# A change to a kernel

A Trainium2 kernel in Tile for eight cores. Each change is traced through the code before it is run; then its result is given, and at the end why.

## The inputs

From the reference program:

~~~python
kernel_name = 'mk_adaln_ffn_d2_seqx_r4_bd82c9'
~~~

The reference program's inputs, by name, type and shape, before any split over the cores:

~~~text
x: bfloat16 [64, 64, 1024]
cond_128: bfloat16 [64, 128]
fside_S_0: bfloat16 [64]
L0_cond_weight: bfloat16 [64, 16, 9]
L0_cond_c_weight: bfloat16 [64, 128]
L0_ffn_W_base: bfloat16 [1024, 1024]
L0_ffn_b_base: bfloat16 [1024]
L0_ffn_W_router: bfloat16 [8, 1024]
L0_ffn_lora_A: bfloat16 [8, 16, 1024]
L0_ffn_lora_B: bfloat16 [8, 1024, 16]
L1_cond_W0: bfloat16 [128, 128]
L1_cond_b0: bfloat16 [128]
L1_cond_W1: bfloat16 [128, 128]
L1_cond_b1: bfloat16 [128]
L1_cond_W2: bfloat16 [128, 8]
L1_cond_b2: bfloat16 [8]
L1_cond_weight: bfloat16 [8, 64, 64, 1]
L1_cond_bias_k: bfloat16 [8, 64]
L1_ffn_W_base: bfloat16 [1024, 1024]
L1_ffn_b_base: bfloat16 [1024]
L1_ffn_W_gate: bfloat16 [8, 1024]
L1_ffn_W_thr: bfloat16 [1024]
L1_ffn_b_thr: bfloat16 [1]
L1_ffn_A_w: bfloat16 [8, 16, 1024]
L1_ffn_B_w: bfloat16 [8, 1024, 16]
~~~

## The kernel

This version passes the check below.

~~~python
from concourse import mybir
import concourse.bass as bass
from contextlib import ExitStack
from concourse.libnrt import PhysicalAddress, get_dma_mask_from_physical, logical_to_physical_core_id
BF = mybir.dt.bfloat16
F32 = mybir.dt.float32
ALU = mybir.AluOpType
ACTF = mybir.ActivationFunctionType
AX = mybir.AxisListType
ALL = ("core_a", "core_b", "hbm")
P = 128
NS = 8
C = 64
L = 1024
KB = 8
XW = 1032
NA = 17
ND0 = KB * NA + L + P
CUT0 = [0, KB * NA + 2 * P, KB * NA + 5 * P, ND0]
PA = 652
PB = 640
GO = 140
BIG = 3.0e38
CHUNKS = [(q, h * 512, 512) for q in range(2) for h in range(2)] + [(2, 0, 512), (2, 512, 256), (2, 768, 256)]
CHUNKS += [(3, h * 256, 256) for h in range(4)]
def input_shard_spec():
    return {
        "x": (ALL, None, None),
        "cond_128": (ALL, None),
        "L0_ffn_W_base": (ALL, None),
        "L0_ffn_W_router": (ALL, None),
        "L0_ffn_lora_A": (ALL, None, None),
        "L0_ffn_lora_B": (None, ALL, None),
        "L1_ffn_W_base": (None, ALL),
        "L1_ffn_W_gate": (None, ALL),
        "L1_ffn_W_thr": (ALL,),
        "L1_ffn_A_w": (None, None, ALL),
        "L1_ffn_B_w": (None, ALL, None),
    }
def kernel(tc, ins, outs):
    nc = tc.nc
    out = outs[0]
    groups = [list(range(8))]
    x = ins["x"]
    with (
        tc.sbuf_pool(name="const", bufs=1) as cp,
        tc.sbuf_pool(name="small", bufs=4) as sp,
        tc.psum_pool(name="pm", bufs=6) as pm,
        tc.psum_pool(name="ph", bufs=1) as ph,
        tc.psum_pool(name="pt", bufs=1) as pt,
        ExitStack() as stack,
    ):
        w0 = [cp.tile([P, 8, b - a], BF, name=f"w0_{a}") for a, b in zip(CUT0, CUT0[1:])]
        wta = cp.tile([P, KB, PA], BF, name="wta")
        wtb = cp.tile([P, KB, PB], BF, name="wtb")
        land = [cp.tile([P, 8, n], BF, name=f"land{i}") for i, (_, _, n) in enumerate(CHUNKS)]
        nch = len(CHUNKS)
        cc = stack.enter_context(tc.collective(
            replica_groups=groups, shared_outs=[*(t[:] for t in w0 + [wta, wtb] + land)], sems=nch + 5,
        ))
        order = stack.enter_context(tc.manual_schedule())
        xx = [cp.tile([P, 2, XW], BF, name=f"xx{q}") for q in range(4)]
        xr = cp.tile([P, 4, L], BF, name="xr")
        def pad(q):
            nc.vector.memset(xx[q][:, :, 0:4], 0.0)
            nc.vector.memset(xx[q][:, :, 1026:XW], 0.0)
        pad(0)
        zero = cp.tile([P, 256], BF, name="zero")
        nc.vector.memset(zero[:], 0.0)
        junk = cp.tile([P, 1], F32, name="junk")
        nc.scalar.activation(junk[:], zero[:, 0:1], ACTF.Gelu)
        def warm(n):
            pw = ph.tile([P, 512], F32, name="h")
            for _ in range(n):
                nc.tensor.matmul(pw[:, 0:256], lhsT=zero[:, 0:P], rhs=zero[:], start=True, stop=True)
        warm(7)
        pad(1)
        ident = cp.tile([P, P], BF, name="ident")
        nc.gpsimd.memset(ident[:], 1.0)
        nc.gpsimd.affine_select(
            out=ident[:], in_=ident[:], compare_op=ALU.is_equal, fill=0.0, base=0,
            pattern=[[-1, P]], channel_multiplier=1,
        )
        ones = cp.tile([1, P], BF, name="ones")
        nc.vector.memset(ones[:], 1.0)
        kmask = cp.tile([P, 8], BF, name="kmask")
        def build_kmask():
            nc.gpsimd.memset(kmask[:], 1.0)
            nc.gpsimd.affine_select(
                out=kmask[:], in_=kmask[:], compare_op=ALU.is_ge, fill=0.0, base=0,
                pattern=[[-8, 8]], channel_multiplier=1,
            )
            nc.gpsimd.affine_select(
                out=kmask[:], in_=kmask[:], compare_op=ALU.is_ge, fill=0.0, base=7,
                pattern=[[8, 8]], channel_multiplier=-1,
            )
        def load_x(eng, q, z):
            eng.dma_start(
                out=xx[q][z:P:2, :, 4 - z:4 - z + L], in_=x[2 * q:2 * q + 2].rearrange("n c l -> c n l")
            )
        def load_r(q):
            nc.sync.dma_start(out=xr[:, q, :], in_=x[2 * q:2 * q + 2].rearrange("n c l -> (n c) l"))
        cwn = cp.tile([C, 16, 9], BF, name="cwn")
        wn0 = cp.tile([P, L], BF, name="wn0")
        an0 = cp.tile([NA, L], BF, name="an0")
        wn1 = cp.tile([P, 8, P], BF, name="wn1")
        an1 = cp.tile([P, P], BF, name="an1")
        rn1 = cp.tile([9, P], BF, name="rn1")
        bn = [cp.tile([P, 8, 16], BF, name=f"bn{i}") for i in range(2)]
        condn = cp.tile([NS, P], BF, name="condn")
        ccwn = cp.tile([C, P], BF, name="ccwn")
        fsb = cp.tile([P, C], BF, name="fsb")
        wc0 = cp.tile([P, P], BF, name="wc0")
        wc1 = cp.tile([P, P], BF, name="wc1")
        wc2 = cp.tile([P, 8], BF, name="wc2")
        bc0 = cp.tile([P, 1], BF, name="bc0")
        bc1 = cp.tile([P, 1], BF, name="bc1")
        b2b = cp.tile([P, 8], BF, name="b2b")
        wk = cp.tile([P, 4, C], BF, name="wk")
        bk = cp.tile([P, C], BF, name="bk")
        nc.vector.memset(bk[:], 0.0)
        bth = cp.tile([P, 1], BF, name="bth")
        brow = cp.tile([1, 2, L], BF, name="brow")
        bb = [cp.tile([P, L], BF, name=f"bb{i}") for i in range(2)]
        nc.sync.dma_start(out=wn0[:], in_=ins["L0_ffn_W_base"][:, :])
        nc.scalar.dma_start(out=an0[0:16, :], in_=ins["L0_ffn_lora_A"].rearrange("e r d -> (e r) d"))
        nc.sync.dma_start(out=an0[16:17, :], in_=ins["L0_ffn_W_router"][:, :])
        nc.scalar.dma_start(out=cwn[:], in_=ins["L0_cond_weight"][:, :, :])
        load_x(nc.sync, 0, 0)
        load_x(nc.scalar, 0, 1)
        load_x(nc.sync, 1, 0)
        load_x(nc.scalar, 1, 1)
        nc.sync.dma_start(out=bn[0][:], in_=ins["L0_ffn_lora_B"].rearrange("e o r -> o e r"))
        nc.gpsimd.dma_start(out=condn[:], in_=ins["cond_128"][:, :])
        nc.gpsimd.dma_start(out=ccwn[:], in_=ins["L0_cond_c_weight"][:, :])
        nc.gpsimd.dma_start(out=fsb[:], in_=ins["fside_S_0"][:].partition_broadcast(P))
        def gather(j, dst, src):
            sem = cc.sems[nch + j]
            inc = cc.remote_dma_broadcast_einops(dst[:], src, remote_sem=sem, repeat="R p f -> S p R f")
            cc.wait_inc(sem, inc, acquire=[dst[:]])
        pay0 = cp.tile([P, ND0], BF, name="pay0")
        pay1 = cp.tile([P, PA + PB], BF, name="pay1")
        nc.vector.memset(pay1[:, P + 9:GO], 0.0)
        def gather0(j):
            gather(j, w0[j], pay0[:, CUT0[j]:CUT0[j + 1]])
        def strided(t, kb):
            o = kb // 4 * 512 + 3 - kb % 4
            return t[:, o:o + 509:4]
        def shard_w0(kbs, copy):
            tw = pm.tile([P, 8, P], BF, name="mm")
            n = len(kbs)
            for j, kb in enumerate(kbs):
                nc.tensor.transpose(tw[:, j, :], strided(wn0, kb), ident[:])
            o = KB * NA + kbs[0] * P
            copy(pay0[:, o:o + n * P], tw[:, 0:n, :].rearrange("p a b -> p (a b)"))
        def shard_a0():
            ta = pt.tile([P, KB, NA + 1], BF, name="t")
            for kb in range(KB):
                nc.tensor.transpose(ta[:, kb, 0:NA], strided(an0, kb), ident[0:NA, 0:NA])
            nc.vector.tensor_copy(pay0[:, 0:KB * NA].rearrange("p (k a) -> p k a", a=NA), ta[:, :, 0:NA])
        def shard_b(i, dst):
            tb = pt.tile([P, P], BF, name="t")
            nc.tensor.transpose(tb[:], bn[i][:].rearrange("o e r -> o (e r)"), ident[:])
            nc.vector.tensor_copy(dst, tb[:])
        def shard_w1():
            tw = pm.tile([P, 8, P], BF, name="mm")
            for b in range(8):
                nc.tensor.transpose(tw[:, b, :], wn1[:, b, :], ident[:])
            for h in range(2):
                c = GO + 512 * h
                dst = pay1[:, c:c + 512].rearrange("d (p b) -> d b p", b=8)
                nc.scalar.copy(dst, tw[:, :, 64 * h:64 * h + 64])
        def shard_a1():
            ta = pt.tile([P, P + 16], BF, name="t")
            nc.tensor.transpose(ta[:, 0:P], an1[:], ident[:])
            nc.tensor.transpose(ta[:, P:P + 9], rn1[:], ident[0:9, 0:9])
            nc.vector.tensor_copy(pay1[:, 0:P + 9], ta[:, 0:P + 9])
        cwd = cp.tile([C, 10, 16, 2], BF, name="cwd")
        nc.vector.memset(cwd[:], 0.0)
        cw = cp.tile([P, 14, 16], BF, name="cw")
        nc.vector.memset(cw[:], 0.0)
        shard_w0([0, 1], nc.vector.tensor_copy)
        shard_a0()
        shard_w0([2, 3, 4], nc.scalar.copy)
        shard_w0([5, 6, 7], nc.scalar.copy)
        gather0(0)
        tct = pt.tile([P, 80], BF, name="t")
        nc.tensor.transpose(tct[:, 0:8], condn[:], ident[0:8, 0:8])
        nc.tensor.transpose(tct[:, 8:72], ccwn[:], ident[0:C, 0:C])
        ct = cp.tile([P, 72], BF, name="ct")
        nc.vector.tensor_copy(ct[:], tct[:, 0:72])
        condT, ccwT = ct[:, 0:8], ct[:, 8:72]
        for z in range(2):
            nc.vector.tensor_copy(cwd[:, 1 - z:10 - z, :, z], cwn[:].rearrange("c i k -> c k i"))
        gather0(1)
        warm(2)
        tcw = ph.tile([P, 10, 16], F32, name="h")
        for a in range(10):
            for g in range(4):
                nc.tensor.matmul(
                    tcw[32 * g:32 * g + 32, a, :], lhsT=cwd[:, a].rearrange("c i z -> c (i z)"),
                    rhs=ident[0:C, 16 * g:16 * g + 16], start=True, stop=True,
                )
        nc.vector.tensor_copy(cw[:, 2:12, :], tcw[:])
        sbc = cp.tile([P, NS * C], F32, name="sbc")
        ps = ph.tile([P, NS, C], F32, name="h")
        for n in range(NS):
            nc.tensor.matmul(ps[:, n, :], lhsT=ct[:, n:n + 1].to_broadcast([P, P]), rhs=ccwT, start=True, stop=True)
        nc.vector.tensor_tensor(
            sbc[:].rearrange("p (n c) -> p n c", c=C), ps[:], fsb[:].unsqueeze(1).to_broadcast([P, NS, C]), op=ALU.add
        )
        y0 = [cp.tile([P, KB, P], BF, name=f"y0_{q}") for q in range(4)]
        def conv(q):
            pcv = [pm.tile([P, 2, 2, C], F32, name="mm") for _ in range(4)]
            for s in range(2):
                for h in range(2):
                    for m in range(6):
                        o = 512 * h + 2 * m
                        for g in range(4):
                            r = slice(32 * g, 32 * g + 32)
                            nc.tensor.matmul(
                                pcv[g][:, s, h, :], lhsT=xx[q][r, s, o:o + 509:4],
                                rhs=cw[r, 2 * m:2 * m + 4, :].rearrange("p f c -> p (f c)"),
                                start=(m == 0), stop=(m == 5),
                            )
            bias = sbc[:, q * P:(q + 1) * P].rearrange("p (s g c) -> p s g c", s=2, g=4)
            dst = y0[q][:].rearrange("p k (s g c) -> p s k g c", s=2, g=4)
            for g in range(4):
                nc.vector.tensor_tensor(
                    dst[:, :, :, g, :], pcv[g][:].rearrange("p s h (f c) -> p s (h f) c", c=16),
                    bias[:, :, g, :].unsqueeze(2).to_broadcast([P, 2, KB, 16]), op=ALU.add,
                )
        conv(0)
        nc.gpsimd.dma_start(out=brow[:, 0, :], in_=ins["L0_ffn_b_base"][:].rearrange("(a l) -> a l", a=1))
        nc.gpsimd.dma_start(out=wc0[:], in_=ins["L1_cond_W0"][:, :])
        nc.gpsimd.dma_start(out=bc0[:], in_=ins["L1_cond_b0"][:].rearrange("(p a) -> p a", a=1))
        def gather_p2():
            shard_b(0, pay0[:, ND0 - P:ND0])
            gather0(2)
        def later_loads():
            pad(2)
            pad(3)
            load_r(0)
            load_x(nc.sync, 2, 0)
            load_x(nc.sync, 2, 1)
            nc.sync.dma_start(out=wn1[:], in_=ins["L1_ffn_W_base"].rearrange("(p b) d -> p b d", b=8))
            load_r(1)
            nc.sync.dma_start(out=an1[:], in_=ins["L1_ffn_A_w"].rearrange("e r d -> (e r) d"))
            nc.sync.dma_start(out=rn1[0:8, :], in_=ins["L1_ffn_W_gate"][:, :])
            nc.sync.dma_start(out=rn1[8:9, :], in_=ins["L1_ffn_W_thr"][:].rearrange("(a c) -> a c", a=1))
            nc.sync.dma_start(out=bn[1][:], in_=ins["L1_ffn_B_w"].rearrange("e o r -> o e r"))
            load_x(nc.sync, 3, 0)
            load_x(nc.sync, 3, 1)
            load_r(2)
            load_r(3)
            nc.gpsimd.dma_start(out=wc1[:], in_=ins["L1_cond_W1"][:, :])
            nc.gpsimd.dma_start(out=bc1[:], in_=ins["L1_cond_b1"][:].rearrange("(p a) -> p a", a=1))
            nc.gpsimd.dma_start(out=wc2[:], in_=ins["L1_cond_W2"][:, :])
            nc.gpsimd.dma_start(out=b2b[:], in_=ins["L1_cond_b2"][:].partition_broadcast(P))
            nc.gpsimd.dma_start(
                out=wk[:], in_=ins["L1_cond_weight"].rearrange("(a k) o i z -> (k o) a (i z)", k=2)
            )
            nc.gpsimd.dma_start(out=bk[0:8, :], in_=ins["L1_cond_bias_k"][:, :])
            nc.gpsimd.dma_start(out=bth[:], in_=ins["L1_ffn_b_thr"][:].partition_broadcast(P))
            nc.gpsimd.dma_start(out=brow[:, 1, :], in_=ins["L1_ffn_b_base"][:].rearrange("(a l) -> a l", a=1))
            build_kmask()
        def spread_bias(i):
            for h in range(0, L, 512):
                pb = pm.tile([P, 512], F32, name="mm")
                nc.tensor.matmul(pb[:], lhsT=ones[:], rhs=brow[:, i, h:h + 512], start=True, stop=True)
                nc.scalar.copy(bb[i][:, h:h + 512], pb[:])
        def residual(eng, q):
            eng.tensor_tensor(xr[:, q, :], xr[:, q, :], bb[0][:], op=ALU.add)
        h1 = cp.tile([P, 8], BF, name="h1")
        h2 = cp.tile([P, 8], BF, name="h2")
        wkd = cp.tile([P, 4, 2, C], BF, name="wkd")
        wkT = cp.tile([P, 8, C], BF, name="wkT")
        lg = cp.tile([P, 8, 8], F32, name="lg")
        lmx = cp.tile([P, 8], F32, name="lmx")
        lsm = cp.tile([P, 8], F32, name="lsm")
        att = cp.tile([P, 8, 8], F32, name="att")
        attb = cp.tile([P, P], BF, name="attb")
        attP = cp.tile([P, 4, 8], F32, name="attP")
        nbth = cp.tile([P, 1], F32, name="nbth")
        krep = cp.tile([P, 16, 8], BF, name="krep")
        bkn = cp.tile([P, C], BF, name="bkn")
        bkd = cp.tile([P, NS, C], BF, name="bkd")
        def hidden(w, b, src, dst):
            pz = ph.tile([P, 8], F32, name="h")
            nc.tensor.matmul(pz[:], lhsT=w[:], rhs=src, start=True, stop=True)
            nc.scalar.activation(dst[:], pz[:], ACTF.Gelu, bias=b[:])
        def att_logits():
            p3 = ph.tile([P, 8, 8], F32, name="h")
            for n in range(NS):
                nc.tensor.matmul(
                    p3[:, n, :], lhsT=h2[:, n:n + 1].to_broadcast([P, P]), rhs=wc2[:], start=True, stop=True
                )
            nc.vector.tensor_tensor(lg[:], p3[:], b2b[:].unsqueeze(1).to_broadcast([P, 8, 8]), op=ALU.add)
            nc.vector.reduce_max(lmx[:], lg[:], axis=AX.X)
            nc.vector.tensor_tensor(lg[:], lg[:], lmx[:].unsqueeze(2).to_broadcast([P, 8, 8]), op=ALU.subtract)
            nc.scalar.activation(lg[:], lg[:], ACTF.Exp)
            nc.vector.tensor_copy(wkd[:], wk[:].unsqueeze(2).to_broadcast([P, 4, 2, C]))
            nc.vector.reduce_sum(lsm[:], lg[:], axis=AX.X)
            nc.vector.reciprocal(lsm[:], lsm[:])
            nc.vector.tensor_tensor(att[:], lg[:], lsm[:].unsqueeze(2).to_broadcast([P, 8, 8]), op=ALU.mult)
            nc.vector.memset(attb[:, C:P], 0.0)
            nc.vector.tensor_copy(attb[:, 0:C], att[:].rearrange("p n k -> p (n k)"))
            av = att[:].rearrange("p (q s) k -> p q s k", s=2)
            nc.vector.tensor_copy(attP[0:C], av[0:C, :, 0, :])
            nc.vector.tensor_copy(attP[C:P], av[C:P, :, 1, :])
            nc.vector.tensor_scalar(nbth[:], bth[:], -1.0, None, op0=ALU.mult)
            nc.gpsimd.tensor_copy(krep[:], ident[:, 0:8].unsqueeze(1).to_broadcast([P, 16, 8]))
        def att_weights():
            twk = pt.tile([P, 4, 2, C], BF, name="t")
            for a in range(4):
                nc.tensor.transpose(
                    twk[:, a].rearrange("p k o -> p (k o)"), wkd[:, a].rearrange("p d i -> p (d i)"), ident[:]
                )
            nc.scalar.copy(wkT[:], twk[:].rearrange("p a k o -> p (a k) o"))
            pbk = ph.tile([P, C], F32, name="h")
            nc.tensor.matmul(
                pbk[:], lhsT=krep[:].rearrange("p n k -> p (n k)"), rhs=bk[:], start=True, stop=True
            )
            nc.scalar.copy(bkn[:], pbk[:])
            nc.gpsimd.tensor_tensor(
                bkd[:], bkn[:].unsqueeze(1).to_broadcast([P, NS, C]),
                kmask[:].unsqueeze(2).to_broadcast([P, NS, C]), op=ALU.mult,
            )
        aggb = cp.tile([P, NS * C], F32, name="aggb")
        attT = cp.tile([P, P], BF, name="attT")
        def aggb_1():
            tat = pt.tile([P, P], BF, name="t")
            nc.tensor.transpose(tat[:], attb[:], ident[:])
            nc.scalar.copy(attT[:], tat[:])
        def aggb_2():
            pab = pm.tile([P, NS * C], F32, name="mm")
            nc.tensor.matmul(pab[:], lhsT=attT[:], rhs=bkd[:].rearrange("p n o -> p (n o)"), start=True, stop=True)
            nc.scalar.copy(aggb[:], pab[:])
        prod = cp.tile([P, 4, C, 8], F32, name="prod")
        aggw = cp.tile([P, 4, C], F32, name="aggw")
        aggd = cp.tile([P, 4, 2, C], BF, name="aggd")
        def agg_prod(eng, q):
            eng.tensor_tensor(
                prod[:, q], wkT[:].rearrange("p k o -> p o k"),
                attP[:, q].unsqueeze(1).to_broadcast([P, C, 8]), op=ALU.mult,
            )
        def agg_sum(q):
            nc.vector.reduce_sum(aggw[:, q], prod[:, q], axis=AX.X)
            nc.vector.tensor_copy(aggd[0:C, q, 0, :], aggw[0:C, q])
            nc.vector.tensor_copy(aggd[C:P, q, 1, :], aggw[C:P, q])
        zf8 = cp.tile([P, 8], F32, name="zf8")
        nc.vector.memset(zf8[:], 0.0)
        def lora_a(layer, yt):
            hp = ph.tile([P, P + 16], F32, name="h")
            for kb in range(KB):
                if layer == 0:
                    o, w = hp[:, 0:P + 8].rearrange("p (e a) -> p e a", a=NA), w0[0][:, :, kb * NA:(kb + 1) * NA]
                else:
                    o, w = hp[:, 0:P + 9], wta[:, kb, 0:P + 9]
                nc.tensor.matmul(o, lhsT=yt[:, kb, :], rhs=w, start=(kb == 0), stop=(kb == KB - 1))
            return hp
        def gates(layer, hp, between=lambda: None):
            ex = sp.tile([P, 8], F32, name="ex")
            w = sp.tile([P, 8], F32, name="w")
            ws = sp.tile([P, 1], F32, name="ws")
            nmx = sp.tile([P, 1], F32, name="nmx")
            if layer == 0:
                hv = hp[:, 0:P + 8].rearrange("p (e a) -> p e a", a=NA)
                lt, hv = hv[:, :, 16], hv[:, :, 0:16]
            else:
                lt, hv = hp[:, P:P + 8], hp[:, 0:P].rearrange("p (e r) -> p e r", r=16)
            if layer == 0:
                m8 = sp.tile([P, 8], F32, name="m8")
                nc.vector.max(m8[:], lt)
                nc.vector.tensor_scalar(nmx[:], m8[:, 0:1], -1.0, None, op0=ALU.mult)
                nc.scalar.activation(ex[:], lt, ACTF.Exp, bias=nmx[:])
                nc.vector.memset(m8[:, 2:8], BIG)
                mr = sp.tile([P, 8], F32, name="mr")
                nc.vector.match_replace(mr[:], m8[:], lt, BIG)
                nc.vector.scalar_tensor_tensor(
                    w[:], mr[:], BIG, ex[:], op0=ALU.is_ge, op1=ALU.mult, accum_out=ws[:]
                )
            else:
                es = sp.tile([P, 1], F32, name="es")
                ez = sp.tile([P, 1], F32, name="ez")
                nc.scalar.activation(ez[:], hp[:, P + 8:P + 9], ACTF.Exp, bias=nbth[:], scale=-1.0)
                nc.vector.reduce_max(nmx[:], lt, axis=AX.X, negate=True)
                nc.scalar.activation(ex[:], lt, ACTF.Exp, bias=nmx[:], accum_out=es[:])
                nc.vector.tensor_scalar(ez[:], ez[:], 1.0, 8.0, op0=ALU.add, op1=ALU.mult)
                nc.vector.reciprocal(ez[:], ez[:])
                between()
                nc.vector.tensor_tensor(es[:], es[:], ez[:], op=ALU.mult)
                nc.vector.scalar_tensor_tensor(
                    w[:], ex[:], es[:], zf8[:], op0=ALU.subtract, op1=ALU.max, accum_out=ws[:]
                )
                nc.vector.scalar_tensor_tensor(ws[:], ws[:], 0.0, ws[:], op0=ALU.is_equal, op1=ALU.add)
            rs = sp.tile([P, 1], F32, name="rs")
            nc.vector.reciprocal(rs[:], ws[:])
            hw = sp.tile([P, 8, 16], BF, name="hw")
            nc.vector.scalar_tensor_tensor(
                hw[:], hv, rs[:],
                w[:].unsqueeze(2).to_broadcast([P, 8, 16]), op0=ALU.mult, op1=ALU.mult,
            )
            return hw
        class Ffn:
            def __init__(self, layer, yt, pieces, evict):
                self.layer, self.yt, self.pieces, self.evict = layer, yt, pieces, evict
                self.accs = {}
            def down(self):
                self.hp = lora_a(self.layer, self.yt)
            def gate(self, *between):
                self.hw = gates(self.layer, self.hp, *between)
            def base(self, i, lo=0, hi=KB):
                c0, n = self.pieces[i]
                if lo == 0:
                    self.accs[i] = pm.tile([P, 512], F32, name="mm")
                acc = self.accs[i][:, 0:n]
                if self.layer == 0:
                    acc = acc.rearrange("p (r o) -> p r o", o=P)
                for kb in range(lo, hi):
                    if self.layer == 0:
                        j = 0 if kb < 2 else 1 if kb < 5 else 2
                        o = KB * NA + kb * P - CUT0[j]
                        w = w0[j][:, c0 // P:(c0 + n) // P, o:o + P]
                    else:
                        w = wta[:, kb, GO + c0:GO + c0 + n] if c0 < 512 else wtb[:, kb, c0 - 512:c0 - 512 + n]
                    nc.tensor.matmul(acc, lhsT=self.yt[:, kb, :], rhs=w, start=(kb == 0), stop=False)
            def turn(self):
                ht = pt.tile([P, P], BF, name="t")
                nc.tensor.transpose(ht[:], self.hw[:].rearrange("p e r -> p (e r)"), ident[:])
                self.hT = sp.tile([P, P], BF, name="hT")
                nc.scalar.mul(self.hT[:], ht[:], 2.0)
            def finish(self, i, evicts=None):
                c0, n = self.pieces[i]
                acc = self.accs[i][:, 0:n]
                b = w0[2][:, c0 // P:(c0 + n) // P, 3 * P:4 * P] if self.layer == 0 else wtb[:, c0 // P:(c0 + n) // P, 512:PB]
                nc.tensor.matmul(
                    acc.rearrange("p (r o) -> p r o", o=P), lhsT=self.hT[:], rhs=b, start=False, stop=True
                )
                for d, m in evicts or [(0, n)]:
                    self.evict(acc[:, d:d + m], c0 + d, m)
                return acc, c0
        x1 = [cp.tile([P, L], BF, name=f"x1_{q}") for q in range(4)]
        x1b = [cp.tile([P, L], BF, name=f"x1b_{q}") for q in range(4)]
        def layer0(q):
            def evict(acc, c0, n):
                nc.vector.tensor_tensor(x1[q][:, c0:c0 + n], acc, xr[:, q, c0:c0 + n], op=ALU.add)
            return Ffn(0, y0[q], [(0, 512), (512, 512)], evict)
        def add_b1(eng, q, lo=0, hi=L):
            eng.tensor_tensor(x1b[q][:, lo:hi], x1[q][:, lo:hi], bb[1][:, lo:hi], op=ALU.add)
        def mix(q, lo=0, hi=KB, n=4):
            for k0 in range(lo, hi, n):
                pcv = pm.tile([P, 4, P], F32, name="mm")
                for b in range(n):
                    nc.tensor.matmul(
                        pcv[:, b, :], lhsT=x1[q][:, (k0 + b) * P:(k0 + b + 1) * P],
                        rhs=aggd[:, q].rearrange("p d o -> p (d o)"), start=True, stop=True,
                    )
                nc.vector.tensor_tensor(
                    y0[q][:, k0:k0 + n, :], pcv[:, 0:n, :],
                    aggb[:, q * P:(q + 1) * P].unsqueeze(1).to_broadcast([P, n, P]), op=ALU.add,
                )
        def layer1(q):
            def evict(acc, c0, n):
                for i, (cq, d0, m) in enumerate(CHUNKS):
                    if cq == q and c0 <= d0 < c0 + n:
                        nc.vector.tensor_tensor(
                            land[i][:, 0, :], acc[:, d0 - c0:d0 - c0 + m], x1b[q][:, d0:d0 + m], op=ALU.add
                        )
            pieces = [(0, 512), (512, 512)], [(0, 512), (512, 256), (768, 256)], [(c, 256) for c in range(0, L, 256)]
            return Ffn(1, y0[q], pieces[max(0, q - 1)], evict)
        f0 = [layer0(q) for q in range(4)]
        f1 = [layer1(q) for q in range(4)]
        nc.vector.memset(aggd[:], 0.0)
        def first(f, mixed=None, extra=()):
            f.base(0, 0, 6)
            if mixed is not None:
                mix(mixed)
            for e in extra:
                e()
            f.base(0, 6, 8)
        def second(f, nxt=None):
            f.base(1, 0, 2)
            f.turn()
            f.base(1, 2, 4)
            f.finish(0)
            if nxt:
                nxt.down()
                nxt.gate()
            f.base(1, 4, 8)
            f.finish(1)
        fa, fb = f0[0], f0[1]
        warm(6)
        fa.down()
        fa.base(0, 0, 2)
        fa.base(1, 0, 2)
        fa.gate()
        conv(1)
        gather_p2()
        later_loads()
        fa.base(0, 2, 5)
        fa.turn()
        fa.base(1, 2, 5)
        fb.down()
        fb.base(0, 0, 2)
        fb.base(1, 0, 2)
        fb.gate()
        spread_bias(0)
        fb.base(0, 2, 5)
        fb.turn()
        fb.base(1, 2, 5)
        residual(nc.vector, 0)
        fa.base(0, 5, 8)
        fa.finish(0)
        fa.base(1, 5, 8)
        fa.finish(1)
        conv(2)
        residual(nc.vector, 1)
        fb.base(0, 5, 8)
        fb.finish(0)
        fb.base(1, 5, 8)
        shard_w1()
        shard_a1()
        gather(3, wta, pay1[:, 0:PA])
        fb.finish(1)
        f0[2].down()
        f0[2].gate()
        hidden(wc0, bc0, condT, h1)
        f0[2].base(0, 0, 4)
        shard_b(1, pay1[:, PA + 512:PA + PB])
        gather(4, wtb, pay1[:, PA:PA + PB])
        hidden(wc1, bc1, h1[:], h2)
        residual(nc.gpsimd, 2)
        f0[2].base(0, 4, 8)
        f0[2].turn()
        f0[2].base(1, 0, 4)
        conv(3)
        att_logits()
        f0[2].finish(0)
        f0[3].down()
        f0[3].gate()
        f0[2].base(1, 4, 8)
        att_weights()
        spread_bias(1)
        for q in range(4):
            agg_prod(nc.gpsimd, q)
        f0[2].finish(1)
        f0[3].base(0, 0, 6)
        residual(nc.vector, 3)
        aggb_1()
        agg_sum(0)
        f0[3].base(0, 6, 8)
        f0[3].turn()
        f0[3].base(1, 0, 2)
        aggb_2()
        f0[3].base(1, 2, 4)
        f0[3].finish(0)
        mix(0)
        f0[3].base(1, 4, 6)
        f1[0].down()
        f1[0].gate()
        f0[3].base(1, 6, 8)
        f0[3].finish(1)
        add_b1(nc.gpsimd, 0)
        add_b1(nc.gpsimd, 1)
        agg_sum(1)
        first(f1[0], 1, [lambda: agg_sum(2)])
        second(f1[0], f1[1])
        first(f1[1], 2, [lambda: add_b1(nc.vector, 2)])
        agg_sum(3)
        second(f1[1], f1[2])
        first(f1[2], 3, [lambda: add_b1(nc.vector, 3)])
        f1[2].turn()
        f1[2].base(1, 0, 4)
        f1[2].finish(0)
        f1[3].down()
        f1[3].gate()
        f1[2].base(1, 4, 8)
        f1[2].finish(1)
        f1[2].base(2)
        f1[2].finish(2)
        f1[3].base(0)
        f1[3].turn()
        f1[3].base(1, 0, 4)
        f1[3].finish(0)
        f1[3].base(1, 4, 8)
        f1[3].finish(1)
        for i in (2, 3):
            f1[3].base(i)
            f1[3].finish(i)
        outv = out.rearrange("(R q s) c l -> q (s c) R l", q=4, s=2)
        def phys(rank, arm):
            chip = arm.logical - arm.logical % 8
            return logical_to_physical_core_id(chip + rank, arm.node_id_4, trn_type="TRN2")
        for arm in tc.SwitchCoreId([mybir.EngineType.Pool, mybir.EngineType.SP], n=256):
            me = arm.logical % 8
            root = phys(0, arm)
            if me == 0:
                cc.wait_entry_barrier(synchronizes=[land[0][:]])
                total = sum(get_dma_mask_from_physical(phys(r, arm), root).bit_count() for r in range(1, 8))
                for i, (q, c0, n) in enumerate(CHUNKS):
                    cc.wait_inc(cc.sems[i], total, acquire=[land[i][:]])
                    nc.sync.dma_start(out=outv[q, :, :, c0:c0 + n], in_=land[i][:])
            else:
                to = PhysicalAddress.from_phys(root, node_id=arm.node_id_4)
                mask = get_dma_mask_from_physical(phys(me, arm), root)
                for i in range(nch):
                    cc.remote_dma(
                        land[i][:, me, :], land[i][:, 0, :], remote_sem=cc.sems[i],
                        pid=to.pnc, routing_id=to.rid, dma_engine_mask=mask,
                    )
~~~

## The check

Each version is built for the chip and then run in the instruction-level simulator with its race detector on. The run must end, and the outputs must be finite and agree with the reference within bounds. A version can fail by a data race, a semaphore race, a deadlock, NaN or inf, wrong values, a read of memory that it has not written, or a refusal by the build. The simulator fills memory that was never written with NaN and refuses most reads of bytes that still belong to an earlier tile. Tile gives a tile its slot at its first write; tiles of one tag take their slots in the order in which the code first writes them, while other ready work may be reordered; a deadlock over slots is found when the kernel is built.

## Change 1, to the kernel above

~~~diff
--- before.py
+++ after.py
@@ -68,12 +68,12 @@
         zero = cp.tile([P, 256], BF, name="zero")
         nc.vector.memset(zero[:], 0.0)
         junk = cp.tile([P, 1], F32, name="junk")
-        nc.scalar.activation(junk[:], zero[:, 0:1], ACTF.Gelu)
+        nc.scalar.activation(junk[:], zero[:, 0:1], ACTF.Exp)
         def warm(n):
             pw = ph.tile([P, 512], F32, name="h")
             for _ in range(n):
                 nc.tensor.matmul(pw[:, 0:256], lhsT=zero[:, 0:P], rhs=zero[:], start=True, stop=True)
-        warm(7)
+        warm(10)
         pad(1)
         ident = cp.tile([P, P], BF, name="ident")
         nc.gpsimd.memset(ident[:], 1.0)
@@ -123,13 +123,12 @@
         brow = cp.tile([1, 2, L], BF, name="brow")
         bb = [cp.tile([P, L], BF, name=f"bb{i}") for i in range(2)]
         nc.sync.dma_start(out=wn0[:], in_=ins["L0_ffn_W_base"][:, :])
-        nc.scalar.dma_start(out=an0[0:16, :], in_=ins["L0_ffn_lora_A"].rearrange("e r d -> (e r) d"))
-        nc.sync.dma_start(out=an0[16:17, :], in_=ins["L0_ffn_W_router"][:, :])
         nc.scalar.dma_start(out=cwn[:], in_=ins["L0_cond_weight"][:, :, :])
-        load_x(nc.sync, 0, 0)
-        load_x(nc.scalar, 0, 1)
-        load_x(nc.sync, 1, 0)
-        load_x(nc.scalar, 1, 1)
+        nc.sync.dma_start(out=an0[0:16, :], in_=ins["L0_ffn_lora_A"].rearrange("e r d -> (e r) d"))
+        nc.gpsimd.dma_start(out=an0[16:17, :], in_=ins["L0_ffn_W_router"][:, :])
+        for q in range(2):
+            load_x(nc.sync, q, 0)
+            load_x(nc.sync, q, 1)
         nc.sync.dma_start(out=bn[0][:], in_=ins["L0_ffn_lora_B"].rearrange("e o r -> o e r"))
         nc.gpsimd.dma_start(out=condn[:], in_=ins["cond_128"][:, :])
         nc.gpsimd.dma_start(out=ccwn[:], in_=ins["L0_cond_c_weight"][:, :])
@@ -184,12 +183,6 @@
         shard_w0([2, 3, 4], nc.scalar.copy)
         shard_w0([5, 6, 7], nc.scalar.copy)
         gather0(0)
-        tct = pt.tile([P, 80], BF, name="t")
-        nc.tensor.transpose(tct[:, 0:8], condn[:], ident[0:8, 0:8])
-        nc.tensor.transpose(tct[:, 8:72], ccwn[:], ident[0:C, 0:C])
-        ct = cp.tile([P, 72], BF, name="ct")
-        nc.vector.tensor_copy(ct[:], tct[:, 0:72])
-        condT, ccwT = ct[:, 0:8], ct[:, 8:72]
         for z in range(2):
             nc.vector.tensor_copy(cwd[:, 1 - z:10 - z, :, z], cwn[:].rearrange("c i k -> c k i"))
         gather0(1)
@@ -203,6 +196,14 @@
                 )
         nc.vector.tensor_copy(cw[:, 2:12, :], tcw[:])
         sbc = cp.tile([P, NS * C], F32, name="sbc")
+        nc.vector.memset(wn1[0:1, 0, 0:1], 0.0)
+        tct = pt.tile([P, 80], BF, name="t")
+        nc.tensor.transpose(tct[:, 0:8], condn[:], ident[0:8, 0:8])
+        nc.tensor.transpose(tct[:, 8:72], ccwn[:], ident[0:C, 0:C])
+        ct = cp.tile([P, 72], BF, name="ct")
+        nc.vector.tensor_copy(ct[:], tct[:, 0:72])
+        condT, ccwT = ct[:, 0:8], ct[:, 8:72]
+        warm(1)
         ps = ph.tile([P, NS, C], F32, name="h")
         for n in range(NS):
             nc.tensor.matmul(ps[:, n, :], lhsT=ct[:, n:n + 1].to_broadcast([P, P]), rhs=ccwT, start=True, stop=True)
@@ -231,6 +232,7 @@
                     bias[:, :, g, :].unsqueeze(2).to_broadcast([P, 2, KB, 16]), op=ALU.add,
                 )
         conv(0)
+        conv(1)
         nc.gpsimd.dma_start(out=brow[:, 0, :], in_=ins["L0_ffn_b_base"][:].rearrange("(a l) -> a l", a=1))
         nc.gpsimd.dma_start(out=wc0[:], in_=ins["L1_cond_W0"][:, :])
         nc.gpsimd.dma_start(out=bc0[:], in_=ins["L1_cond_b0"][:].rearrange("(p a) -> p a", a=1))
@@ -238,21 +240,17 @@
             shard_b(0, pay0[:, ND0 - P:ND0])
             gather0(2)
         def later_loads():
-            pad(2)
-            pad(3)
-            load_r(0)
-            load_x(nc.sync, 2, 0)
-            load_x(nc.sync, 2, 1)
             nc.sync.dma_start(out=wn1[:], in_=ins["L1_ffn_W_base"].rearrange("(p b) d -> p b d", b=8))
-            load_r(1)
             nc.sync.dma_start(out=an1[:], in_=ins["L1_ffn_A_w"].rearrange("e r d -> (e r) d"))
             nc.sync.dma_start(out=rn1[0:8, :], in_=ins["L1_ffn_W_gate"][:, :])
             nc.sync.dma_start(out=rn1[8:9, :], in_=ins["L1_ffn_W_thr"][:].rearrange("(a c) -> a c", a=1))
+            pad(2)
+            load_x(nc.sync, 2, 0)
+            load_r(0)
+            load_x(nc.sync, 2, 1)
             nc.sync.dma_start(out=bn[1][:], in_=ins["L1_ffn_B_w"].rearrange("e o r -> o e r"))
-            load_x(nc.sync, 3, 0)
-            load_x(nc.sync, 3, 1)
+            load_r(1)
             load_r(2)
-            load_r(3)
             nc.gpsimd.dma_start(out=wc1[:], in_=ins["L1_cond_W1"][:, :])
             nc.gpsimd.dma_start(out=bc1[:], in_=ins["L1_cond_b1"][:].rearrange("(p a) -> p a", a=1))
             nc.gpsimd.dma_start(out=wc2[:], in_=ins["L1_cond_W2"][:, :])
@@ -286,11 +284,11 @@
         bkn = cp.tile([P, C], BF, name="bkn")
         bkd = cp.tile([P, NS, C], BF, name="bkd")
         def hidden(w, b, src, dst):
-            pz = ph.tile([P, 8], F32, name="h")
+            pz = pm.tile([P, 8], F32, name="mm")
             nc.tensor.matmul(pz[:], lhsT=w[:], rhs=src, start=True, stop=True)
             nc.scalar.activation(dst[:], pz[:], ACTF.Gelu, bias=b[:])
         def att_logits():
-            p3 = ph.tile([P, 8, 8], F32, name="h")
+            p3 = pm.tile([P, 8, 8], F32, name="mm")
             for n in range(NS):
                 nc.tensor.matmul(
                     p3[:, n, :], lhsT=h2[:, n:n + 1].to_broadcast([P, P]), rhs=wc2[:], start=True, stop=True
@@ -317,7 +315,7 @@
                     twk[:, a].rearrange("p k o -> p (k o)"), wkd[:, a].rearrange("p d i -> p (d i)"), ident[:]
                 )
             nc.scalar.copy(wkT[:], twk[:].rearrange("p a k o -> p (a k) o"))
-            pbk = ph.tile([P, C], F32, name="h")
+            pbk = pm.tile([P, C], F32, name="mm")
             nc.tensor.matmul(
                 pbk[:], lhsT=krep[:].rearrange("p n k -> p (n k)"), rhs=bk[:], start=True, stop=True
             )
@@ -492,82 +490,84 @@
         fa, fb = f0[0], f0[1]
         warm(6)
         fa.down()
+        gather_p2()
+        fa.gate()
+        later_loads()
         fa.base(0, 0, 2)
         fa.base(1, 0, 2)
-        fa.gate()
-        conv(1)
-        gather_p2()
-        later_loads()
+        fb.down()
+        fb.gate()
+        fb.base(0, 0, 2)
+        fb.base(1, 0, 2)
         fa.base(0, 2, 5)
         fa.turn()
         fa.base(1, 2, 5)
-        fb.down()
-        fb.base(0, 0, 2)
-        fb.base(1, 0, 2)
-        fb.gate()
-        spread_bias(0)
+        hidden(wc0, bc0, condT, h1)
         fb.base(0, 2, 5)
         fb.turn()
+        spread_bias(0)
+        residual(nc.vector, 0)
         fb.base(1, 2, 5)
-        residual(nc.vector, 0)
+        hidden(wc1, bc1, h1[:], h2)
         fa.base(0, 5, 8)
         fa.finish(0)
-        fa.base(1, 5, 8)
-        fa.finish(1)
-        conv(2)
-        residual(nc.vector, 1)
-        fb.base(0, 5, 8)
-        fb.finish(0)
-        fb.base(1, 5, 8)
         shard_w1()
         shard_a1()
         gather(3, wta, pay1[:, 0:PA])
+        fa.base(1, 5, 8)
+        fa.finish(1)
+        residual(nc.vector, 1)
+        att_logits()
+        fb.base(0, 5, 8)
+        fb.finish(0)
+        conv(2)
+        shard_b(1, pay1[:, PA + 512:PA + PB])
+        gather(4, wtb, pay1[:, PA:PA + PB])
+        pad(3)
+        load_x(nc.sync, 3, 0)
+        load_x(nc.sync, 3, 1)
+        load_r(3)
+        fb.base(1, 5, 8)
+        att_weights()
+        agg_prod(nc.gpsimd, 0)
         fb.finish(1)
         f0[2].down()
         f0[2].gate()
-        hidden(wc0, bc0, condT, h1)
-        f0[2].base(0, 0, 4)
-        shard_b(1, pay1[:, PA + 512:PA + PB])
-        gather(4, wtb, pay1[:, PA:PA + PB])
-        hidden(wc1, bc1, h1[:], h2)
-        residual(nc.gpsimd, 2)
-        f0[2].base(0, 4, 8)
+        residual(nc.vector, 2)
+        agg_sum(0)
+        f0[2].base(0, 0, 6)
+        aggb_1()
+        spread_bias(1)
+        f0[2].base(0, 6, 8)
         f0[2].turn()
-        f0[2].base(1, 0, 4)
+        f0[2].base(1, 0, 2)
+        aggb_2()
+        f0[2].base(1, 2, 4)
+        mix(0)
+        f0[2].finish(0)
+        f0[2].base(1, 4, 8)
+        f0[2].finish(1)
+        for q in range(1, 4):
+            agg_prod(nc.gpsimd, q)
+        add_b1(nc.gpsimd, 0)
+        add_b1(nc.gpsimd, 1)
+        f1[0].down()
+        f1[0].gate()
+        f1[0].base(0)
+        f1[0].turn()
         conv(3)
-        att_logits()
-        f0[2].finish(0)
+        agg_sum(1)
+        f1[0].base(1, 0, 4)
+        residual(nc.vector, 3)
+        f1[0].finish(0)
         f0[3].down()
         f0[3].gate()
-        f0[2].base(1, 4, 8)
-        att_weights()
-        spread_bias(1)
-        for q in range(4):
-            agg_prod(nc.gpsimd, q)
-        f0[2].finish(1)
-        f0[3].base(0, 0, 6)
-        residual(nc.vector, 3)
-        aggb_1()
-        agg_sum(0)
-        f0[3].base(0, 6, 8)
-        f0[3].turn()
-        f0[3].base(1, 0, 2)
-        aggb_2()
-        f0[3].base(1, 2, 4)
-        f0[3].finish(0)
-        mix(0)
-        f0[3].base(1, 4, 6)
-        f1[0].down()
-        f1[0].gate()
-        f0[3].base(1, 6, 8)
-        f0[3].finish(1)
-        add_b1(nc.gpsimd, 0)
-        add_b1(nc.gpsimd, 1)
-        agg_sum(1)
-        first(f1[0], 1, [lambda: agg_sum(2)])
-        second(f1[0], f1[1])
+        f1[0].base(1, 4, 8)
+        f1[0].finish(1)
+        first(f0[3], 1, [lambda: agg_sum(2)])
+        second(f0[3], f1[1])
+        agg_sum(3)
         first(f1[1], 2, [lambda: add_b1(nc.vector, 2)])
-        agg_sum(3)
         second(f1[1], f1[2])
         first(f1[2], 3, [lambda: add_b1(nc.vector, 3)])
         f1[2].turn()
~~~

### Trace

1. Hunks, in the diff's order.
   - The warm-up activation becomes `ACTF.Exp` into `junk`, and `warm(7)` becomes `warm(10)` (tag `h`).
   - `an0`, `cwn` and `xx[0..1]` loads change queue and order. `an0[16:17]` goes to gpsimd.
   - The `tct`/`ct` block moves below the `cw` copy. A one-element memset of `wn1` and a `warm(1)` are added.
   - `conv(1)` moves directly after `conv(0)`.
   - `later_loads` is reordered. `pad(3)`, the `xx[3]` loads and `load_r(3)` leave it.
   - `pz`, `p3` and `pbk` move from tag `h` (1 slot) to tag `mm` (6 slots).
   - The main sequence is reordered, and f1[0] now runs before f0[3].

2. `nc.scalar.activation(junk[:], zero[:, 0:1], ACTF.Exp)`: `zero` is memset first, exp(0) is 1, and nothing reads `junk`. Three more warm matmuls rewrite columns 0:256 of one `h` tile that has no reader. Both are harmless.

3. Loads. `an0` rows 0..15 and row 16 are both still written before `shard_a0` transposes `strided(an0, kb)`. `load_x` with z=0 writes columns 4..1027, and pad writes 1026..1031, so they overlap at 1026 and 1027. Is the pad still first? `pad(0)` and `pad(1)` stand before the loads. `pad(2)` stands before `load_x(nc.sync, 2, 0)`, and `pad(3)` before `load_x(nc.sync, 3, 0)`. Tile tracks the write-after-write and makes each DMA wait, so the zeros cannot land on top of data.

4. `nc.vector.memset(wn1[0:1, 0, 0:1], 0.0)` writes one bf16 element in SBUF, legal on the Vector engine. The later DMA of `wn1[:]` covers all of [128, 8, 128], that element included, and `shard_w1` reads after it. Tile orders memset, DMA and read, so the value is the weight.

5. Moved `ct`: who reads `condT` or `ccwT` before the new place? The block between holds the `cwd` copies, `gather0(1)`, `warm(2)` and the `tcw` matmuls, and none of them names either. First readers are the `ps` matmuls and later `hidden(wc0, bc0, condT, h1)`. Tag `h` goes tcw, warm(1), ps; `nc.vector.tensor_copy(cw[:, 2:12, :], tcw[:])` frees the first, and warm's tile has only its matmul. No later instruction is needed to release either.

6. Tag `mm` is the real question: does any allocation need a slot whose release lies later on the tensor queue? `conv(0)` takes 4 tiles and `conv(1)` 4. The third tile of `conv(1)` waits for an evict of `conv(0)`, which stands earlier on Vector. Afterwards all are free.
   - fa.base(0), fa.base(1), fb.base(0), fb.base(1): 4 live.
   - `hidden(wc0…)`: 5, freed by the Gelu.
   - `spread_bias(0)`: two tiles, 6 at most, freed by ScalarE copies that wait on nothing later.
   - `hidden(wc1…)`: 5. `fa.finish(0)` drops fa's first: 3 held, and `shard_w1` makes 4.
   - `fa.finish(1)`: 2 held; `att_logits` makes 3. `fb.finish(0)`: 1 held; `conv(2)` makes 5.
   - `att_weights` takes one beside fb's second: 2.
   
   Six slots suffice here. A ring order is not demanded: the version before held fa's first tile over `conv(1)`'s four, fb's two and more.

7. The middle and end of the same count. f0[2].base(0) holds 1; `spread_bias(1)` makes 3. base(1) holds 2; `aggb_2` makes 3; `mix(0)` adds two, at most 5 even with aggb's still in flight. After both finishes, f1[0].base(0) holds 1 and `conv(3)` makes 5. base(1,0,4) makes 2 held. `first(f0[3], 1, …)` has one plus two of `mix(1)`, and `second` holds two. Never above 6.

8. Tag `h` in the main sequence: each `down()` tile must be fully read by `gate()` before the next `down()`. The pairs are fa, fb, f0[2], f1[0], f0[3], f1[1], each `down` followed by its own `gate` before another `down`. Nothing else uses `h` after `warm(6)`. Tag `t`: every tile of a helper (shard_b, ht, ta, twk, tat) is copied out by that helper, and `tct` by the `ct` copy right after its transposes, so that one slot is never held across another.

9. The `sp` tiles have 4 slots. `hw` of fa and fb overlap (2 live). For `hT`, fa's and fb's overlap; f1[0]'s is done with `f1[0].finish(1)` before f0[3]'s `turn`. No shortage.

10. Values through the new order, residual side. `residual(q)` needs `bb[0]`: `spread_bias(0)` is before `residual(nc.vector, 0)`. residual 0 precedes fa.finish(0), residual 1 fb.finish(0), residual 2 f0[2].finish(0), residual 3 `second(f0[3], …)`. `load_r(3)` stands far before residual 3. Each finish therefore adds a biased residual.

11. Aggregation side. att_logits reads `h2`, `wc2`, `b2b`, `wk` and `bth`, all loaded in `later_loads`. `agg_prod(nc.gpsimd, 0)` follows `att_weights`, which writes `wkT`; `agg_sum(0)` follows it. `mix(0)` needs `aggd[:, 0]`, `aggb` (after `aggb_2`) and `x1[0]` (fa finished). `agg_prod` for 1..3 precedes `agg_sum(1)`. `agg_sum(1)` precedes `mix(1)`; `agg_sum(2)` is an extra of `first(f0[3], 1, …)`, ahead of `mix(2)`; `agg_sum(3)` precedes `mix(3)`.

12. Does `mix` overwrite a `y0[q]` still needed? `mix(0)` comes after fa's last base, `mix(1)` after fb's, `mix(2)` after f0[2]'s, `mix(3)` after `second(f0[3], …)`. `conv(3)` writes `y0[3]` before f0[3].down. f1[1].down inside `second(f0[3], f1[1])` follows `mix(1)`. Every f1 reads mixed data.

13. `x1b`: `add_b1` 0 and 1 follow `spread_bias(1)` and fb.finish(1), and precede f1[0].finish(0). `add_b1` 2 precedes f1[2]'s finishes; `add_b1` 3 runs after f0[3] is finished. `land` slot 0 is thus fed with written bytes.

14. Could the collective waits close a cycle? gather(3) sends pay1 0:652 after `shard_w1` and `shard_a1` fill 0..136 and 140..; the memset fills 137..139. gather(4) sends 652:1292 after `shard_b(1, …)`. Each uses its own semaphore, `nch + j`. The engine that waits is not printed. Taking Pool: `wc0` and `brow` 0 are queued before `gather_p2`, the L1 loads after it and before gather(3), and `krep` before gather(4). The tensor work ahead of each payload needs from Pool only what is queued before that gather. `shard_b(0)` needs w0[0] at most, through `fa.down`. Taking SP: wn1, xx[2] and `bn[1]` are queued before the gather that needs them, and xx[3] is first wanted by `conv(3)`. Neither choice forms a cycle.

15. PSUM conflicts: the Trainium skill says different row tiles may not write one bank together; conv gives each g its own `pcv[g]` tile, and tiles padded to a bank keep `pz`, `p3` and `pbk` apart from open accumulators. A `start=True` there clears only its own bank.

16. Weighing: no fault was found. The riskiest change is the small attention tiles in tag `mm` while four accumulators are open; it is closed by the count of 6 at `spread_bias(0)`, where each tile ends with `nc.scalar.copy(bb[i][:, h:h + 512], pb[:])`. The forecast is that the version will pass.

Verdict before the run: it passes the check (chance of passing: 88 in 100).

### Result

The version passed the check.

## Why change 1 passed

A near version read memory that it had not written, or went out of bounds:

~~~text
concourse.bass_interp.WorkerFailure: Worker process crashed during simulation: 1 (exit code 1), 2 (exit code 1), 3 (exit code 1), 4 (exit code 1), 5 (exit code 1), 6 (exit code 1), 7 (exit code 1), 8 (exit code 1)
Worker 1 raised RuntimeError: Attempt to read data for sbuf tensor wkT_515 (id: 68) accessed memory that's uninitialized
(The other workers' errors are in this exception's `raised`, and on stderr.)
~~~

From that version to this one:

~~~diff
--- before.py
+++ after.py
@@ -528,10 +528,10 @@
         load_x(nc.sync, 3, 1)
         load_r(3)
+        fb.base(1, 5, 8)
+        att_weights()
         agg_prod(nc.gpsimd, 0)
-        fb.base(1, 5, 8)
         fb.finish(1)
         f0[2].down()
         f0[2].gate()
-        att_weights()
         residual(nc.vector, 2)
         agg_sum(0)
~~~

The easiest place to break was the aggregation product. The change takes `agg_prod(nc.gpsimd, 0)` out of the loop over `q` and runs it far earlier. It reads `wkT[:].rearrange("p k o -> p o k")` and `attP[:, q]`. The only writer of `wkT` is `nc.scalar.copy(wkT[:], ...)` inside `att_weights()`; `attP` is written in `att_logits()`, earlier still.

Here the order is `fb.base(1, 5, 8)`, `att_weights()`, `agg_prod(nc.gpsimd, 0)`. The copy is traced before the GpSimd read, so Tile has a producer to make the read wait for.

The near version called `agg_prod(nc.gpsimd, 0)` first and `att_weights()` only after `f0[2].gate()`. Its message says that sbuf tensor `wkT_515` "accessed memory that's uninitialized", which matches that read; the message does not name the reading instruction, but `agg_prod` is the only reader of `wkT` in the code, and its call for `q` = 0 is the only one that this diff puts before `att_weights()`.

The deciding rule comes from the code and the message: Tile by itself makes a read wait only for a write already traced, and a GpSimd read of unwritten SBUF is refused. The kernel before the change was protected by calling `att_weights()` ahead of its loop of four `agg_prod` calls.

On a chip. No chip run of this version is shown, and a pass in the simulator leaves that open.

The trace in hindsight. Step 11 decided it: "`agg_prod(nc.gpsimd, 0)` follows `att_weights`, which writes `wkT`".
Step 11 is false in "`h2` … all loaded in `later_loads`": `hidden(wc1, bc1, h1[:], h2)` writes `h2`, before `att_logits()`.
Step 1's "loads change queue and order" is false of `cwn` as to the queue: it stays on `nc.scalar` and only its place changes.
Step 8's "The pairs are" lists six; there are eight, f1[2] and f1[3] too, and both keep the order.
Step 14 guessed at "The engine that waits": `cc.wait_inc` by default executes nothing and holds no engine; later accesses of the acquired buffer wait, so the wait itself needs no separate cases for Pool and SP.
Step 16's "while four accumulators are open" fits only `hidden`; `att_logits` has two open and `att_weights` one. It ranked slots above the `wkT` order.
The pass settles the slot-deadlock doubt.

To carry over. When a change pulls one call out of a loop and runs it earlier, list each buffer that call reads and check that the helper writing it is called before the new place.
